# A change to a kernel

A Trainium2 kernel in raw Bass for eight cores. Each change is traced through the code before it is run; then its result is given, and at the end why.

## The inputs

From the reference program:

~~~python
kernel_name = 'mk_conv_seq_d1_conv_nchw256_8d740e'
_drawn_inputs = setup_inputs
def setup_inputs(seed: int = 0):
    np.random.seed(seed)
    _w = jnp.asarray
    def _rec_inputs():
        import jax
        import jax.numpy as jnp
        _gk = jax.random.key(seed)
        x = -0.0002091 + 1 * jax.random.normal(jax.random.fold_in(_gk, 1), (32, 256, 56, 56), jnp.float32)
        return x
    x = _rec_inputs()
    def _L0_conv_setup():
        import jax, jax.numpy as jnp
        import numpy as np
        B, C, H, W = (32, 256, 56, 56)
        WS = 7
        NH = 4
        DH = 64
        CMID = 256
        EPS = 1e-05
        def _depthwise(x, w):
            return jax.lax.conv_general_dilated(x, w, window_strides=(1, 1), padding='SAME', feature_group_count=x.shape[1], dimension_numbers=('NCHW', 'OIHW', 'NCHW'))
        key = jax.random.key(seed)
        ks = jax.random.split(key, 12)
        return {'x': jax.random.normal(ks[0], (B, C, H, W), jnp.float32), 'bn_gamma': jnp.ones((C,), jnp.float32), 'bn_beta': jnp.zeros((C,), jnp.float32), 'bn_mean': jnp.zeros((C,), jnp.float32), 'bn_var': jnp.ones((C,), jnp.float32), 'w_qk': jax.random.normal(ks[1], (2 * C, C), jnp.float32) * 0.05, 'w_v': jax.random.normal(ks[2], (CMID, C), jnp.float32) * 0.05, 'w_conv3': jax.random.normal(ks[3], (CMID, 1, 3, 3), jnp.float32) * 0.1, 'w_conv5': jax.random.normal(ks[4], (CMID, 1, 5, 5), jnp.float32) * 0.1, 'w_conv7': jax.random.normal(ks[5], (CMID, 1, 7, 7), jnp.float32) * 0.1, 'attn_w': jax.random.uniform(ks[6], (1, CMID, 1, 1), jnp.float32), 'c3_w': jax.random.uniform(ks[7], (1, CMID, 1, 1), jnp.float32), 'c5_w': jax.random.uniform(ks[8], (1, CMID, 1, 1), jnp.float32), 'c7_w': jax.random.uniform(ks[9], (1, CMID, 1, 1), jnp.float32), 'w_proj': jax.random.normal(ks[10], (C, CMID), jnp.float32) * 0.05}
    _L0_conv_all = _L0_conv_setup()
    _L0_conv_in = {k: v for k, v in _L0_conv_all.items() if k in ('bn_gamma', 'bn_beta', 'bn_mean', 'bn_var', 'w_qk', 'w_v', 'w_conv3', 'w_conv5', 'w_conv7', 'attn_w', 'c3_w', 'c5_w', 'c7_w', 'w_proj', )}
    del _L0_conv_all
    return {
        "x": x,
        "L0_conv_bn_gamma": _L0_conv_in["bn_gamma"],
        "L0_conv_bn_beta": _L0_conv_in["bn_beta"],
        "L0_conv_bn_mean": _L0_conv_in["bn_mean"],
        "L0_conv_bn_var": _L0_conv_in["bn_var"],
        "L0_conv_w_qk": _L0_conv_in["w_qk"],
        "L0_conv_w_v": _L0_conv_in["w_v"],
        "L0_conv_w_conv3": _L0_conv_in["w_conv3"],
        "L0_conv_w_conv5": _L0_conv_in["w_conv5"],
        "L0_conv_w_conv7": _L0_conv_in["w_conv7"],
        "L0_conv_attn_w": _L0_conv_in["attn_w"],
        "L0_conv_c3_w": _L0_conv_in["c3_w"],
        "L0_conv_c5_w": _L0_conv_in["c5_w"],
        "L0_conv_c7_w": _L0_conv_in["c7_w"],
        "L0_conv_w_proj": _L0_conv_in["w_proj"],
    }
def setup_inputs(seed=0):
    import zlib
    import numpy as np
    out = dict(_drawn_inputs(seed))
    spreads = {'L0_conv_bn_gamma': (1.0, 0.2),
     'L0_conv_bn_beta': (0.0, 0.1),
     'L0_conv_bn_mean': (0.0, 0.1),
     'L0_conv_bn_var': (1.0, 0.2)}
    factors = {}
    for name, (base, spread) in spreads.items():
        noise = np.random.default_rng([zlib.crc32(name.encode()), seed]).standard_normal(out[name].shape)
        drawn = base * np.exp(spread * noise) if base else spread * noise
        out[name] = jnp.asarray(drawn.astype(out[name].dtype))
    for name, factor in factors.items():
        out[name] = (out[name] * factor).astype(out[name].dtype)
    return out
~~~

## The kernel

This version passes the check below. Parts that the changes do not touch are left out, as marked.

~~~python
from contextlib import ExitStack
import concourse.bass as bass
from concourse import mybir
ALU = mybir.AluOpType
ACT = mybir.ActivationFunctionType
F32 = mybir.dt.float32
F16 = mybir.dt.float16
AX_X = mybir.AxisListType.X
NCORES = 8
P = 128
WS = 7
T = WS * WS
DH = 64
EPS = 1e-5
def window_attention_block(nc, x, w_qk_t, w_v_t, w_proj_t, bn, taps_in, out):
    B, C, HW = x.shape
    H = W = 56
    N1, N2 = H // WS, W // WS
    KC = C // P
    ROW = N2 * T
    PAD = ROW + DH - T
    PAIRS = N2 // 2
    CP = P
    T2 = 2 * T
    BANK = 512
    WB = BANK // P
    NW = N1 * N2
    CB = BANK // NW
    CSTEPS = CP // (2 * CB)
    YW = 4
    SCALE = float(DH) ** -0.5
    G2 = 13
    UP = 64.0
    UP_OUT = 8.0
    PASSES = ((0, 0), (0, 1), (1, 0))
    NP = len(PASSES)
    QUARTERS = ((0, 0), (1, 1), (0, 1), (1, 0))
    TAP_GROUPS = -(-T // WB)
    WARM_UP = 28
    ctx = ExitStack()
    with ctx:
        def sb(name, shape, dt=F32):
            return ctx.enter_context(nc.sbuf_tensor(name, shape, dt))
        def sem(name):
            return ctx.enter_context(nc.semaphore(name))
        ps = ctx.enter_context(nc.psum_tensor("ps", [P, 8, BANK], F32))
        QKB, VB, SB, OB = 0, 2, 4, 6
        QK_ORDER = (2, 3, 0, 1)
        CONVB, CONVB_LAST = (QKB, SB, QKB, SB, OB, QKB, OB, SB), (QKB, SB, VB, QKB, SB, VB, OB, SB)
        CTB = (OB, QKB)
        def conv_banks(i):
            return CONVB if i + 1 < B else CONVB_LAST
        xb = sb("xb", [P, 2, KC, HW])
        xf = sb("xf", [P, 2, KC, ROW])
        xn = sb("xn", [P, 2, 2, KC, N2, DH], F16)
        q = sb("q", [P, 2, KC, PAD], F16)
        k = sb("k", [P, 2, KC, ROW], F16)
        kd_flat = sb("kd", [P, 2 * KC * 2 * ROW], F16)
        vc = sb("vc", [P, NW * CP])
        O = sb("O", [P, 2, N1, ROW])
        taps = sb("taps", [P, 2 * CP * T2 + P - T2], F16)
        Pn = sb("Pn", [P, PAIRS, KC, 2, T])
        ph = sb("ph", [P, 2, 2, PAIRS // 2, KC, 2, DH], F16)
        pt = sb("pt", [P, 2, 2 * PAIRS * KC // 2, P], F16)
        xc_flat = sb("xc", [P, 2 * 2 * 2 * ROW], F16)
        mx = sb("mx", [P, 2, N2])
        sm = sb("sm", [P, 2, N2])
        rs = sb("rs", [P, 2, N2])
        wqk = sb("wqk", [P, 2, KC, 2 * C], F16)
        wv = sb("wv", [P, 2, KC, 2, CP], F16)
        wp = sb("wp", [P, 2, 2, C], F16)
        ident = sb("ident", [P, P])
        zero = sb("zero", [P, 1])
        bnp = sb("bnp", [P, 4, KC])
        bna = sb("bna", [P, 5, KC])
        consts = sb("consts", [P, 2, KC])
# ... lines 77 to 80 left out
        kd_rows = kd_flat[:].rearrange("p (e u o t) -> p e u o t", u=2, o=KC, e=2)
        xc = xc_flat[:].rearrange("p (u r e t) -> p u r e t", u=2, r=2, e=2)
        NS, NF = WS * G2 * WS, 2 * C
# ... lines 84 to 87 left out
        def staged(n, parts=P):
            used[0] += n
            return stage[0:parts, used[0] - n:used[0]]
        NQ, NV = KC * 2 * C, KC * 2 * CP
        w_in = staged(NQ + NV + 2 * C)
        NK = KC * (T + 25 + 9 + 3) + 2
# ... lines 94 to 128 left out
        x_second = sem("x_second_rows_loaded")
        x_loaded = sem("x_loaded")
        stored = sem("stored")
        xf_ready = sem("xf_ready")
        xn_hi = sem("xn_hi")
        xn_lo = sem("xn_lo")
        qk_done = sem("qk_done")
        qk_hi = sem("qk_hi")
        qk_lo = sem("qk_lo")
        k_spread = sem("k_spread")
        v_done = sem("v_done")
        v_hi = sem("v_hi")
        v_lo = sem("v_lo")
        s_done = sem("s_done")
        max_ready = sem("max_ready")
        s_read = sem("s_read")
        exp_ready = sem("exp_ready")
        sum_ready = sem("sum_ready")
        rec_ready = sem("rec_ready")
# ... lines 148 to 161 left out
        proj_done = sem("proj_done")
        res_done = sem("res_done")
        R1, R2, R4 = N1, 2 * N1, 4 * N1
        C2 = 2 * CSTEPS
        XC_POOL = 5
        XC_VECTOR = N1 - XC_POOL
        def xc_pool(i):
            return XC_POOL if i + 1 < B else 0
        x_v = x.rearrange("b (k p) n -> b p k n", p=P)
        out_v = out.rearrange("b (k p) n -> b p k n", p=P)
        def rows_of(t, lo, hi, a=slice(0, WS)):
            return t.rearrange("p (a i w) -> p a i w", a=WS, i=N1)[:, a, lo:hi]
        EARLY, LATE = 2 * KC, KC
        def pixels(t, r):
            v = t.rearrange("p (a i b j) -> p i j a b", a=WS, i=N1, b=WS, j=N2)
            return v[:, r]
        def tokens(t):
            return t.rearrange("p (j t) -> p j t", t=T)
        Pw = Pn[:, :, :, :, 0:T].rearrange("p (b r) o e k -> p b (r o e) k", b=2)
        S = ps[:, SB:SB + 2, 0:ROW].rearrange("p b (g k) -> p b g k", k=T)
        vq = vc[:].bitcast(F16).rearrange("p (u x c y) -> p u x c y", u=2, x=NW // YW, y=YW)
        conv = vc[0:T2].rearrange("p (h x c y) -> p h x c y", h=2, x=NW // YW, y=YW // 2)
        tap_cols = taps[:, 0:2 * CP * T2].rearrange("p (u c k) -> p u c k", u=2, c=CP)
        taps_f32 = taps[:].bitcast(F32)
        TAP_WORDS = (2 * CP * T2 + P - T2) // 2
        DVE_CLEARS, ACT_CLEARS = TAP_WORDS // 8, 2 * (TAP_WORDS // 8)
        CLEAR = TAP_WORDS // 16
        def qk_parts(u, g):
            src = ps[:, (QKB, QKB + 1, VB, VB + 1)[g], 0:ROW]
            h = QK_ORDER[g]
            return (q[:, u, h, 0:ROW] if h < KC else k[:, u, h - KC]), src
        def wqk_half(half, u):
            n = slice((1 - half) * C, (2 - half) * C)
            return wqk[:, u, :, n], w_in[:, 0:NQ].rearrange("p (k n) -> p k n", k=KC)[:, :, n]
        def window(n):
            return divmod(n, YW)
        def v_parts(u, r, b):
            x0 = (r % N1 * N2 + b * WB) // YW
            bank = (VB if r == N1 else QKB) + b
            return [(vq[:, u, x0 + x],
                     ps[:, bank, x * YW * CP:(x + 1) * YW * CP].rearrange("p (y c) -> p c y", y=YW))
                    for x in range(WB // YW)]
        def v_head(u, n, ob):
            x, y = window(n)
            return vq[:, u, x, ob * DH:(ob + 1) * DH, y]
        def p_split(u, b):
            return ph[:, b, u, :, :, :, 0:T].rearrange("p r o e k -> p (r o e) k")
        def conv_part(i, s, b):
            cps = slice((2 * s + b) * CB, (2 * s + b + 1) * CB)
            return conv[:, :, :, cps], ps[0:T2, conv_banks(i)[s] + b].rearrange("p (n h x y) -> p h x n y", n=CB, h=2, y=YW // 2)
        def tap_part(g, u, e):
            n = min(WB, T - g * WB)
            return (tap_cols[DH * e:DH * e + T, u, :, T * e + g * WB:T * e + g * WB + n],
                    ps[DH * e:DH * e + T, SB + u, 0:n * P].rearrange("p (k c) -> p c k", k=n))
        TAPS_BY_ROW = (0, 0, 2, 4, 6, 8, 10, 12, TAP_GROUPS)
        SCORES_BY_ROW = (0, 8, 12)
        SHIFT_ROWS, SUM_ROWS = (2, 3), (5, 6)
        CONV_BEFORE, CONV_BEFORE_LAST = 2, 3
        LOAD_ROWS, STORE_ROWS = range(2, 2 + EARLY), range(2 + EARLY, 2 + EARLY + KC)
        HALF = N1 // 2
        STORES = 2 * KC
        TAPS_IN_ROW = [range(*TAPS_BY_ROW[r:r + 2]) for r in range(N1)]
        block = ctx.enter_context(nc.Block())
        @block.sync
        def _(sp):
            def load(n, kc, lo, hi, a=slice(0, WS)):
                sp.dma_start(rows_of(xb[:, n % 2, kc], lo, hi, a),
                             rows_of(x_v[n][:, kc], lo, hi, a)).then_inc(x_loaded, 16)
            def store(n, kc, lo, hi):
                sp.dma_start(rows_of(out_v[n][:, kc], lo, hi), rows_of(xb[:, n % 2, kc], lo, hi)).then_inc(stored, 16)
            sp.dma_start(bnp[:], bn).then_inc(bn_loaded, 16)
            for kc in range(KC):
                sp.dma_start(rows_of(xb[:, 0, kc], 0, 1), rows_of(x_v[0][:, kc], 0, 1)).then_inc(x_first, 16)
            sp.dma_start(w_in[:, 0:NQ], w_qk_t).then_inc(wqk_loaded, 16)
            sp.dma_start(k_in, taps_in).then_inc(loads, 16)
            sp.dma_start(w_in[:, NQ:NQ + NV], w_v_t).then_inc(wv_loaded, 16)
            for kc in range(KC):
                sp.dma_start(rows_of(xb[:, 0, kc], 1, 4), rows_of(x_v[0][:, kc], 1, 4)).then_inc(x_second, 16)
            def spread_k(i, r):
                sp.wait_ge(qk_lo, i * R4 + 4 * r + KC)
                for e in range(2):
                    p = slice(DH * e, DH * (e + 1))
                    sp.dma_start(kd_rows[p, e], k[p]).then_inc(k_spread, 16)
            def turn_p(i, r):
                for b in range(2):
                    sp.wait_ge(p_lo, i * R2 + 2 * r + b + 1)
                    if r or i:
                        sp.wait_ge(pv_done, i * R1 + r)
                    sp.dma_start_transpose(pt[:, b], ph[:, b].rearrange("p u r o e k -> p (u r o e k)")).then_inc(
                        p_turned, 16)
            spread_k(0, 0)
            sp.dma_start(w_in[:, NQ + NV:], w_proj_t).then_inc(wp_loaded, 16)
            for kc in range(KC):
                sp.dma_start(rows_of(xb[:, 0, kc], 4, N1), rows_of(x_v[0][:, kc], 4, N1)).then_inc(x_loaded, 16)
            for i in range(B):
                for r in range(1, N1 + 1):
                    if i + 1 < B and r in LOAD_ROWS:
                        sp.wait_ge(s_done, i * R2 + 2 * r)
                        if i and r == LOAD_ROWS[0]:
                            sp.wait_ge(stored, (i * STORES - KC) * 16)
                        kc, part = divmod(r - LOAD_ROWS[0], 2)
                        load(i + 1, kc, 0, HALF, (slice(0, WS // 2), slice(WS // 2, WS))[part])
                    elif i and r in STORE_ROWS:
                        sp.wait_ge(s_done, i * R2 + 2 * r)
                        store(i - 1, r - STORE_ROWS[0], HALF, N1)
                    if r < N1 or i + 1 < B:
                        spread_k(i, r)
                    if i == 0 or r > 1:
                        turn_p(i, r - 1)
                if i + 1 < B:
                    if i:
                        sp.wait_ge(stored, i * STORES * 16)
                    for kc in range(KC):
                        load(i + 1, kc, HALF, N1)
                    sp.wait_ge(res_done, (i + 1) * R2 + 2 * HALF)
                    for kc in range(KC):
                        store(i, kc, 0, HALF)
                    turn_p(i, N1)
            last, cuts = B - 1, (0, 5, N1)
            for lo, hi in zip(cuts, cuts[1:]):
                for kc in range(KC):
                    sp.wait_ge(res_done, B * R2 + 2 * (hi - 1) + kc + 1)
                    sp.dma_start(rows_of(out_v[last][:, kc], lo, hi),
                                 rows_of(xb[:, last % 2, kc], lo, hi)).then_inc(stored, 16)
            sp.wait_ge(stored, (last * STORES + KC * (len(cuts) - 1)) * 16)
        @block.gpsimd
        def _(pool):
# ... lines 289 to 295 left out
            nc.gpsimd.memset(xn[:].rearrange("p u b k j t -> p (u b k j) t")[:, :, T:], 0.0).then_inc(pads_zero, 1)
            nc.gpsimd.memset(q[:].rearrange("p u o t -> p (u o) t")[:, :, ROW:], 0.0).then_inc(pads_zero, 1)
            nc.gpsimd.memset(kd_flat[:].bitcast(F32), 0.0).then_inc(pads_zero, 1)
            nc.gpsimd.memset(ph[:].rearrange("p b u r o e k -> p (b u r o e) k")[:, :, T:], 0.0).then_inc(pads_zero, 1)
            R = WS // 2
# ... lines 301 to 307 left out
            def merge_taps():
                steps = [3]
                pool.wait_ge(loads, 16)
                def then(ins):
                    steps[0] += 1
                    ins.then_inc(pool_chain, 1)
                    pool.wait_ge(pool_chain, steps[0])
                def weight(w, n):
                    flat = w.rearrange("p o a b -> p o (a b)")
                    then(nc.gpsimd.tensor_tensor(flat, flat, cw[:, n].unsqueeze(2).broadcast_to(list(flat.shape)),
                                                 ALU.mult))
# ... lines 319 to 325 left out
                one = w7[:, :, WS // 2, WS // 2]
                nc.gpsimd.tensor_tensor(one, one, ones[:].broadcast_to([P, KC]), ALU.add).then_inc(weff_ready, 1)
            def clear_taps(lo, hi):
                for at in range(lo, hi, CLEAR):
                    m = nc.gpsimd.memset(taps_f32[:, at:min(at + CLEAR, hi)], 0.0)
                m.then_inc(taps_zero, 1)
# ... lines 332 to 336 left out
            def split_xn(i, r):
                if r >= 2:
                    pool.wait_ge(v_done, i * R2 + 2 * (r - 1))
                    pool.wait_ge(qk_done, i * R4 + 4 * (r - 1))
                pool.wait_ge(xf_ready, KC * (i * R1 + r + 1))
                whole = xf[:, r % 2].rearrange("p k (j t) -> p k j t", t=T)
                high, low = (xn[:, u, r % 2, :, :, 0:T] for u in range(2))
                nc.gpsimd.tensor_tensor(high, whole, ones[:].unsqueeze(2).unsqueeze(3).broadcast_to([P, KC, N2, T]),
                                        ALU.mult).then_inc(xn_hi, 1)
                pool.wait_ge(xn_hi, i * R1 + r)
                nc.gpsimd.tensor_tensor(low, whole, high, ALU.subtract).then_inc(xn_lo, 1)
            def normalise_p(i, r):
                for b in range(2):
                    pool.wait_ge(rec_ready, i * R2 + 2 * r + b + 1)
                    nc.gpsimd.tensor_tensor(Pw[:, b], Pw[:, b], rs[:, b].unsqueeze(2).broadcast_to([P, N2, T]),
                                            ALU.mult).then_inc(p_ready, 1)
            def p_low(i, r):
                for b in range(2):
                    pool.wait_ge(p_hi, i * R2 + 2 * r + b + 1)
                    nc.gpsimd.tensor_tensor(p_split(1, b), Pw[:, b], p_split(0, b), ALU.subtract).then_inc(p_lo, 1)
            def xc_low(i, r):
                for b in range(2 if r < xc_pool(i) else 1):
                    t = slice(b * WB * T, (b + 1) * WB * T)
                    pool.wait_ge(xc_hi, i * R2 + 2 * r + b + 1)
                    nc.gpsimd.tensor_tensor(xc[:, 1, r % 2, :, t], O[:, :, r, t], xc[:, 0, r % 2, :, t],
                                            ALU.subtract).then_inc(xc_lo, 1)
# ... lines 363 to 380 left out
        def _(pe):
            def transpose_weff():
                pe.wait_ge(weff_ready, 1)
                for ob in range(KC):
                    m = nc.tensor.transpose(ps[0:T, SB, ob * P:(ob + 1) * P],
                                            w7[:, ob].rearrange("p a b -> p (a b)"), ident[:])
                m.then_inc(weff_t_done, 1)
            def build_taps(r, g):
# ... lines 389 to 394 left out
                for k in range(g * WB, min(g * WB + WB, T)):
                    a, b = k // WS, k % WS
                    for u in range(2):
                        for e in range(2):
                            to = ps[DH * e:DH * e + T, SB + u, (k % WB) * P:(k % WB + 1) * P]
                            m = nc.tensor.matmul(to.rearrange("p (o d) -> p o d", d=DH),
                                                 shift[:, b, WS - 1 - a:2 * WS - 1 - a].rearrange("p a b -> p (a b)"),
                                                 weff[:, u, :, e], start=True, stop=True)
                m.then_inc(taps_done, 1)
            def project_qk(i, r, groups):
                pe.wait_ge(xn_lo, i * R1 + r + 1)
                for g in groups:
                    if r and g < 2:
                        pe.wait_ge(v_lo, i * R2 + 2 * (r - 1) + g + 1)
                    elif r == 1:
                        pe.wait_ge(res_done, (i + 1) * R2)
                    if r and g >= 2:
                        pe.wait_ge(qk_lo, i * R4 + 4 * (r - 1) + g + 1)
                    h = QK_ORDER[g]
                    for n, (u, v) in enumerate(PASSES):
                        for kc in range(KC):
                            m = nc.tensor.matmul(tokens(qk_parts(0, g)[1]), wqk[:, u, kc, h * P:(h + 1) * P],
                                                 xn[:, v, r % 2, kc, :, 0:T], start=(n == 0 and kc == 0),
                                                 stop=(n == NP - 1 and kc == KC - 1))
                    m.then_inc(qk_done, 1)
            def project_v(i, r, b):
                pe.wait_ge(xn_lo, i * R1 + r + 1)
                pe.wait_ge(qk_lo, i * R4 + 4 * r + b + 1 + (KC if r == N1 else 0))
                bank = (VB if r == N1 else QKB) + b
                for j in range(b * WB, (b + 1) * WB):
                    for n, (u, v) in enumerate(PASSES):
                        for kc in range(KC):
                            for e in range(2):
                                m = nc.tensor.matmul(ps[DH * e:DH * (e + 1), bank, j % WB * CP:(j % WB + 1) * CP],
                                                     xn[:, u, r % 2, kc, j], wv[:, v, kc, e],
                                                     start=(n == 0 and kc == 0), stop=(n == NP - 1 and kc == KC - 1))
                m.then_inc(v_done, 1)
            def scores_start(i, r):
                pe.wait_ge(qk_lo, i * R4 + 4 * (r + 1))
                pe.wait_ge(k_spread, (i * R1 + r + 1) * 2 * 16)
                if i == 0 and r == 0:
                    pe.wait_ge(weff_lo, 1)
                if i == 0 and r < N1:
                    pe.wait_ge(taps_hi, TAPS_BY_ROW[r + 1])
                    pe.wait_ge(taps_lo, TAPS_BY_ROW[r + 1])
            def scores(i, r, g):
                p, ob, w = g // 4, g // 2 % 2, g % 2
                t = (2 * p + w) * T
                b, s = p // 2, (p % 2 * KC + ob) * T2
                if r and g % N2 == 0:
                    pe.wait_ge(s_read, i * R2 + 2 * (r - 1) + b + 1)
                for n, (u, v) in enumerate(PASSES):
                    m = nc.tensor.matmul(tokens(ps[DH * w:DH * (w + 1), SB + b, s:s + T2]), q[:, u, ob, t:t + DH],
                                         kd[:, v, ob, :, 2 * p + w], start=(n == 0), stop=(n == NP - 1))
                if g % N2 == N2 - 1:
                    m.then_inc(s_done, 1)
            def all_scores(i, r):
                scores_start(i, r)
                for g in range(2 * N2):
                    scores(i, r, g)
            def attend(i, r):
                pe.wait_ge(p_turned, (i * R1 + r + 1) * 2 * 16)
                pe.wait_ge(v_lo, i * R2 + 2 * (r + 1))
                if r:
                    pe.wait_ge(o_read, i * R2 + 2 * r)
                for j in range(N2):
                    for n, (u, v) in enumerate(PASSES):
                        for e, ob in QUARTERS:
                            rows = slice(DH * e, DH * (e + 1))
                            g, at = j // 2 % 2 * KC + ob, j % 2 * DH
                            m = nc.tensor.matmul(ps[DH * ob:DH * (ob + 1), OB + e, j * T:(j + 1) * T],
                                                 v_head(u, r * N2 + j, ob)[rows],
# ... lines 467 to 469 left out
            def convolve_bank(i, s, b):
# ... lines 471 to 479 left out
                elif first in (QKB, VB) and i + 1 < B:
                    pe.wait_ge(qk_lo, (i + 1) * R4 + 4 * (first == VB) + 2 * (first == QKB))
                elif first == OB:
                    pe.wait_ge(o_read, (i + 1) * R2)
# ... lines 484 to 491 left out
            def convolve(i, steps):
                for s in steps:
                    for b in range(2):
                        convolve_bank(i, s, b)
            def transpose_conv(i, r):
                if r == 0:
                    pe.wait_ge(conv_read, (i + 1) * CSTEPS)
                    pe.wait_ge(conv_read_b, (i + 1) * CSTEPS)
                for j in range(N2):
                    if r >= 2 and j % WB == 0:
                        pe.wait_ge(xcs_ready, i * R2 + 2 * (r - 2) + j // WB + 1)
                    x, y = window(r * N2 + j)
                    m = nc.tensor.transpose(ps[:, CTB[r % 2] + j // WB, j % WB * T2:(j % WB + 1) * T2],
                                            conv[:, y // 2, x, :, y % 2], ident[0:T2, 0:T2])
                    if j % WB == WB - 1:
                        m.then_inc(ct_done, 1)
            def project_out(i, r):
# ... lines 509 to 514 left out
                for ob in range(KC):
                    if r:
                        pe.wait_ge(res_done, (i + 1) * R2 + 2 * (r - 1) + ob + 1)
                    elif i + 1 < B:
                        pe.wait_ge(v_lo, (i + 1) * R2 + ob + 1)
                    for n, (u, v) in enumerate(PASSES):
                        for e in range(2):
# ... lines 522 to 579 left out
        def _(act):
# ... lines 581 to 587 left out
            def normalise(i, r, halves=range(KC)):
                image = i + r // N1
                if image == 0 and r == 0:
                    act.wait_ge(x_first, 16 * KC)
                elif image == 0 and r == 1:
                    act.wait_ge(x_second, 16 * KC)
                elif image == 0 and r == 4:
                    act.wait_ge(x_loaded, 16 * KC)
                elif r == N1:
                    act.wait_ge(x_loaded, (image * (EARLY + LATE)) * 16)
                elif image and r == HALF:
                    act.wait_ge(x_loaded, (KC + image * (EARLY + LATE)) * 16)
                if r >= 2:
                    act.wait_ge(xn_lo, i * R1 + r - 1)
                for kc in halves:
                    nc.scalar.activation(
                        xf[:, r % 2, kc].rearrange("p (j a b) -> p j a b", a=WS, b=WS),
                        pixels(xb[:, image % 2, kc], r % N1), ACT.Identity,
                        bias=bna[:, 3, kc:kc + 1], scale=bna[:, 2, kc:kc + 1]).then_inc(xf_ready, 1)
            def qk_high(i, r, groups):
                if r and 0 in groups:
                    act.wait_ge(s_done, i * R2 + 2 * r)
                for g in groups:
                    act.wait_ge(qk_done, i * R4 + 4 * r + g + 1)
                    nc.scalar.mul(*qk_parts(0, g), 1.0 / UP).then_inc(qk_hi, 1)
            def v_high(i, r, banks=range(2)):
                for b in banks:
                    if r == N1 and b == 0:
                        act.wait_ge(ct_done, i * R2 + 2)
                    act.wait_ge(v_done, i * R2 + 2 * r + b + 1)
                    for dst, src in v_parts(0, r, b):
                        m = nc.scalar.mul(dst, src, 1.0 / UP)
                    m.then_inc(v_hi, 1)
            def exponentials(i, r, halves=range(2)):
                for b in halves:
                    act.wait_ge(s_read, i * R2 + 2 * r + b + 1)
                    nc.scalar.activation(Pw[:, b], Pw[:, b], ACT.Exp, scale=SCALE).then_inc(exp_ready, 1)
            def p_high(i, r):
                for b in range(2):
                    act.wait_ge(p_ready, i * R2 + 2 * r + b + 1)
                    if r or i:
                        act.wait_ge(p_turned, (i * R1 + r) * 2 * 16)
                    nc.scalar.copy(p_split(0, b), Pw[:, b]).then_inc(p_hi, 1)
            def read_o(i, r):
                act.wait_ge(pv_done, i * R1 + r + 1)
                for e in range(2):
                    nc.scalar.mul(O[:, e, r], ps[:, OB + e, 0:ROW], aw[:, e:e + 1]).then_inc(o_read, 1)
            def read_conv(i, s):
                if s == 0:
                    act.wait_ge(pv_done, (i + 1) * R1)
                act.wait_ge(conv_done, i * C2 + 2 * s + 1)
                nc.scalar.mul(*conv_part(i, s, 0), 1.0 / (UP * UP_OUT)).then_inc(conv_read, 1)
            def xc_high(i, r):
                if r >= 2:
                    act.wait_ge(proj_done, i * R2 + 2 * (r - 1))
                for b in range(2):
                    act.wait_ge(xcs_ready, i * R2 + 2 * r + b + 1)
                    t = slice(b * WB * T, (b + 1) * WB * T)
                    nc.scalar.copy(xc[:, 0, r % 2, :, t], O[:, :, r, t]).then_inc(xc_hi, 1)
            def read_taps(g):
                act.wait_ge(taps_done, g + 1)
                for e in range(2):
                    m = nc.scalar.copy(*tap_part(g, 0, e))
                m.then_inc(taps_hi, 1)
            normalise(0, 0)
            act.wait_ge(wqk_loaded, 16)
            for half in range(2):
                nc.scalar.mul(*wqk_half(half, 0), UP).then_inc(wqk_hi, 1)
            act.wait_ge(wv_loaded, 16)
            nc.scalar.mul(wv[:, 0].rearrange("p k e n -> p (k e n)"), w_in[:, NQ:NQ + NV], UP).then_inc(weights_hi, 1)
            act.wait_ge(shift_drawn, 1)
            nc.scalar.copy(shift, shift_f32).then_inc(shift_ready, 1)
# ... lines 660 to 663 left out
            act.wait_ge(weff_t_done, 1)
            nc.scalar.mul(weff_flat[:, 0], ps[0:T, SB, 0:C], UP).then_inc(weff_hi, 1)
            act.wait_ge(loads, 16)
            nc.scalar.mul(aw[:], aw_in, 1.0 / UP_OUT).then_inc(aw_ready, 1)
            v_high(0, 0)
            normalise(0, 2)
            for i in range(B):
                ahead = i + 1 < B
                for r in range(1, N1 + 1):
                    taps_here = TAPS_IN_ROW[r] if i == 0 and r < N1 else ()
                    if i == 0 or r > 1:
                        exponentials(i, r - 1)
                    if r < N1 or ahead:
                        qk_high(i, r, (0, 1))
                    if i == 0 and r == 1:
                        act.wait_ge(taps_zero, 4)
                    if r < N1 and (ahead or r + 2 < N1):
                        normalise(i, r + 2, (0,))
                    if i == 0 or r > 1:
                        p_high(i, r - 1)
                    for g in taps_here[0:1]:
                        read_taps(g)
                    if r < N1 or ahead:
                        qk_high(i, r, (2, 3))
                    for g in taps_here[1:]:
                        read_taps(g)
                    if r >= 2:
                        read_o(i, r - 2)
                    if i == 0 and r == 1:
                        act.wait_ge(wp_loaded, 16)
                        nc.scalar.mul(wp[:, 0].rearrange("p e n -> p (e n)"), w_in[:, NQ + NV:],
                                      UP_OUT).then_inc(weights_hi, 1)
                    if r < N1:
                        v_high(i, r, (0,))
                        v_high(i, r, (1,))
                        if ahead or r + 2 < N1:
                            normalise(i, r + 2, (1,))
                for s in (0, 1):
                    read_conv(i, s)
                read_o(i, N1 - 1)
                for s in range(2, CSTEPS):
                    read_conv(i, s)
                if ahead:
                    v_high(i, N1, (0,))
                xc_high(i, 0)
# ... lines 709 to 719 left out
        def _(dve):
            steps = [0]
            def then(ins):
                steps[0] += 1
                ins.then_inc(chain, 1)
                dve.wait_ge(chain, steps[0])
# ... lines 726 to 729 left out
            dve.wait_ge(bn_loaded, 16)
            nc.vector.tensor_tensor(vare, var, consts[:, 0], ALU.add).then_inc(var_ready, 1)
            nc.vector.memset(taps_f32[:, 0:DVE_CLEARS], 0.0).then_inc(taps_zero, 1)
            dve.wait_ge(root_ready, 1)
            then(nc.vector.reciprocal(tmp, root))
# ... lines 735 to 739 left out
            then(nc.vector.tensor_tensor(tmp, mean, scale, ALU.mult))
            nc.vector.tensor_tensor(bias, beta, tmp, ALU.subtract).then_inc(bn_ready, 1)
            def low(dst, whole, scale, high):
                return nc.vector.scalar_tensor_tensor(out=dst, in0=whole, scalar=scale, in1=high, op0=ALU.mult,
                                                      op1=ALU.subtract)
            def weights_low(n):
                w, cols, up = ((wv, slice(NQ, NQ + NV), UP), (wp, slice(NQ + NV, NQ + NV + 2 * C), UP_OUT))[n]
                dve.wait_ge(weights_hi, n + 1)
                names = "abc"[:len(w.shape) - 2]
                flat = f"p {' '.join(names)} -> p ({' '.join(names)})"
                low(w[:, 1].rearrange(flat), w_in[:, cols], up, w[:, 0].rearrange(flat)).then_inc(weights_lo, 1)
            whole = xf[:, 0].rearrange("p k (j t) -> p k j t", t=T)
            high0, low0 = (xn[:, u, 0, :, :, 0:T] for u in range(2))
            dve.wait_ge(ident_ready, 1)
            for kc in range(KC):
                dve.wait_ge(xf_ready, kc + 1)
                then(nc.vector.tensor_tensor(high0[:, kc], whole[:, kc],
                                             ones[:].unsqueeze(2).broadcast_to([P, N2, T]), ALU.mult))
                m = nc.vector.tensor_tensor(low0[:, kc], whole[:, kc], high0[:, kc], ALU.subtract)
            m.then_inc(xn_lo, 1)
            for half in range(2):
                dve.wait_ge(wqk_hi, half + 1)
                high, w = wqk_half(half, 0)
                low(wqk_half(half, 1)[0], w, UP, high).then_inc(wqk_lo, 1)
            nc.vector.memset(sm[:], 0.0).then_inc(res_done, R2)
            def qk_low(i, r, groups):
                for g in groups:
                    dve.wait_ge(qk_hi, i * R4 + 4 * r + g + 1)
                    low(*qk_parts(1, g), 1.0 / UP, qk_parts(0, g)[0]).then_inc(qk_lo, 1)
            def v_low(i, r, banks=range(2)):
                for b in banks:
                    dve.wait_ge(v_hi, i * R2 + 2 * r + b + 1)
                    for (dst, src), (high, _) in zip(v_parts(1, r, b), v_parts(0, r, b)):
                        m = low(dst, src, 1.0 / UP, high)
                    m.then_inc(v_lo, 1)
            def softmax_shift(i, r, halves=range(2)):
                for b in halves:
                    n = i * R2 + 2 * r + b + 1
                    dve.wait_ge(s_done, n)
                    nc.vector.tensor_reduce(mx[:, b], S[:, b], AX_X, ALU.max).then_inc(max_ready, 1)
                    dve.wait_ge(max_ready, n)
                    if r or i:
                        dve.wait_ge(p_lo, n - 2)
                    nc.vector.tensor_tensor(Pw[:, b], S[:, b], mx[:, b].unsqueeze(2).broadcast_to([P, N2, T]),
                                            ALU.subtract).then_inc(s_read, 1)
            def softmax_sum(i, r, halves=range(2)):
                for b in halves:
                    n = i * R2 + 2 * r + b + 1
                    dve.wait_ge(exp_ready, n)
                    nc.vector.tensor_reduce(sm[:, b], Pw[:, b], AX_X, ALU.add).then_inc(sum_ready, 1)
                    dve.wait_ge(sum_ready, n)
                    nc.vector.reciprocal(rs[:, b], sm[:, b]).then_inc(rec_ready, 1)
            def read_conv(i, s):
                if s == 0:
                    dve.wait_ge(pv_done, (i + 1) * R1)
                dve.wait_ge(conv_done, i * C2 + 2 * s + 2)
                dst, src = conv_part(i, s, 1)
                nc.vector.tensor_scalar(dst, src, 1.0 / (UP * UP_OUT), None, ALU.mult).then_inc(conv_read_b, 1)
            def combine(i, r):
                if r == 0:
                    dve.wait_ge(o_read, (i + 1) * R2)
                for b in range(2):
                    dve.wait_ge(ct_done, i * R2 + 2 * r + b + 1)
                    t = slice(b * WB * T, (b + 1) * WB * T)
                    o = O[:, :, r, t].rearrange("p e (j q) -> p e j q", q=T)
                    nc.vector.tensor_tensor(
                        o, ps[:, CTB[r % 2] + b, 0:WB * T2].rearrange("p (j e q) -> p e j q", j=WB, e=2), o,
                        ALU.add).then_inc(xcs_ready, 1)
            def xc_low(i, r):
                t = slice(WB * T, 2 * WB * T)
                dve.wait_ge(xc_hi, i * R2 + 2 * r + 2)
                nc.vector.tensor_tensor(xc[:, 1, r % 2, :, t], O[:, :, r, t], xc[:, 0, r % 2, :, t],
                                        ALU.subtract).then_inc(xc_lo_b, 1)
            def residual(i, r):
                for ob in range(KC):
                    dve.wait_ge(proj_done, i * R2 + 2 * r + ob + 1)
                    px = pixels(xb[:, i % 2, ob], r)
                    nc.vector.tensor_tensor(px, ps[:, VB + ob, 0:ROW].rearrange("p (j a b) -> p j a b", a=WS, b=WS),
                                            px, ALU.add).then_inc(res_done, 1)
            def read_taps(g):
                dve.wait_ge(taps_done, g + 1)
                for e in range(2):
                    m = nc.vector.tensor_copy(*tap_part(g, 1, e))
                m.then_inc(taps_lo, 1)
            weights_low(0)
            qk_low(0, 0, (0, 1))
            qk_low(0, 0, (2, 3))
            dve.wait_ge(weff_hi, 1)
            low(weff_flat[:, 1], ps[0:T, SB, 0:C], UP, weff_flat[:, 0]).then_inc(weff_lo, 1)
            v_low(0, 0)
            softmax_shift(0, 0)
            for i in range(B):
                ahead = i + 1 < B
                for r in range(1, N1 + 1):
                    taps_here = TAPS_IN_ROW[r] if i == 0 and r < N1 else ()
                    if i == 0 or r > 1:
                        softmax_sum(i, r - 1)
# ... lines 837 to 871 left out
def kernel(x, L0_conv_bn_gamma, L0_conv_bn_beta, L0_conv_bn_mean, L0_conv_bn_var, L0_conv_w_qk, L0_conv_w_v,
# ... lines 873 to 878 left out
    B, C, H, W = x.shape
    KC = C // P
    BC = B // NCORES
    def halves(a):
        a = np.asarray(a)
        return np.ascontiguousarray(np.moveaxis(a.reshape(KC, P, *a.shape[1:]), 0, 1))
# ... lines 885 to 900 left out
    args = [nc.dram_tensor(f"in_{n}", a.shape, mybir.dt.from_np(a.dtype), kind="ExternalInput").ap()
            for n, a in arrays.items()]
    out = nc.dram_tensor("out_x", (BC, C, H * W), F32, kind="ExternalOutput").ap()
# ... lines 904 to 909 left out
~~~

## The check

Each version is built for the chip and then run in the instruction-level simulator with its race detector on. The run must end, and the outputs must be finite and agree with the reference within bounds. A version can fail by a data race, a semaphore race, a deadlock, NaN or inf, wrong values, a read of memory that it has not written, or a refusal by the build. The simulator fills memory that was never written with NaN and refuses most reads of bytes that still belong to an earlier tile.

## Change 1, to the kernel above

~~~diff
--- before.py
+++ after.py
@@ -21,7 +21,8 @@
     PAD = ROW + DH - T
     PAIRS = N2 // 2
     CP = P
-    T2 = 2 * T
+    T1 = T + 1
+    T2 = 2 * T1
     BANK = 512
     WB = BANK // P
     NW = N1 * N2
@@ -54,7 +55,6 @@
         xf = sb("xf", [P, 2, KC, ROW])
         xn = sb("xn", [P, 2, 2, KC, N2, DH], F16)
         q = sb("q", [P, 2, KC, PAD], F16)
-        k = sb("k", [P, 2, KC, ROW], F16)
         kd_flat = sb("kd", [P, 2 * KC * 2 * ROW], F16)
         vc = sb("vc", [P, NW * CP])
         O = sb("O", [P, 2, N1, ROW])
@@ -135,7 +135,6 @@
         qk_done = sem("qk_done")
         qk_hi = sem("qk_hi")
         qk_lo = sem("qk_lo")
-        k_spread = sem("k_spread")
         v_done = sem("v_done")
         v_hi = sem("v_hi")
         v_lo = sem("v_lo")
@@ -173,8 +172,10 @@
             return t.rearrange("p (a i w) -> p a i w", a=WS, i=N1)[:, a, lo:hi]
         EARLY, LATE = 2 * KC, KC
         def pixels(t, r):
-            v = t.rearrange("p (a i b j) -> p i j a b", a=WS, i=N1, b=WS, j=N2)
+            v = t.rearrange("p (a i b j) -> p i a b j", a=WS, i=N1, b=WS, j=N2)
             return v[:, r]
+        def in_pixel_order(t):
+            return t.rearrange("p (j a b) -> p a b j", a=WS, b=WS)
         def tokens(t):
             return t.rearrange("p (j t) -> p j t", t=T)
         Pw = Pn[:, :, :, :, 0:T].rearrange("p (b r) o e k -> p b (r o e) k", b=2)
@@ -186,10 +187,13 @@
         TAP_WORDS = (2 * CP * T2 + P - T2) // 2
         DVE_CLEARS, ACT_CLEARS = TAP_WORDS // 8, 2 * (TAP_WORDS // 8)
         CLEAR = TAP_WORDS // 16
+        def qk_psum(g):
+            return ps[:, (QKB, QKB + 1, VB, VB + 1)[g], 0:ROW]
         def qk_parts(u, g):
-            src = ps[:, (QKB, QKB + 1, VB, VB + 1)[g], 0:ROW]
-            h = QK_ORDER[g]
-            return (q[:, u, h, 0:ROW] if h < KC else k[:, u, h - KC]), src
+            src, h = qk_psum(g), QK_ORDER[g]
+            if h < KC:
+                return [(q[:, u, h, 0:ROW], src)]
+            return [(kd_rows[DH * e:DH * (e + 1), e, u, h - KC], src[DH * e:DH * (e + 1)]) for e in range(2)]
         def wqk_half(half, u):
             n = slice((1 - half) * C, (2 - half) * C)
             return wqk[:, u, :, n], w_in[:, 0:NQ].rearrange("p (k n) -> p k n", k=KC)[:, :, n]
@@ -211,7 +215,7 @@
             return conv[:, :, :, cps], ps[0:T2, conv_banks(i)[s] + b].rearrange("p (n h x y) -> p h x n y", n=CB, h=2, y=YW // 2)
         def tap_part(g, u, e):
             n = min(WB, T - g * WB)
-            return (tap_cols[DH * e:DH * e + T, u, :, T * e + g * WB:T * e + g * WB + n],
+            return (tap_cols[DH * e:DH * e + T, u, :, T1 * e + g * WB:T1 * e + g * WB + n],
                     ps[DH * e:DH * e + T, SB + u, 0:n * P].rearrange("p (k c) -> p c k", k=n))
         TAPS_BY_ROW = (0, 0, 2, 4, 6, 8, 10, 12, TAP_GROUPS)
         SCORES_BY_ROW = (0, 8, 12)
@@ -237,11 +241,6 @@
             sp.dma_start(w_in[:, NQ:NQ + NV], w_v_t).then_inc(wv_loaded, 16)
             for kc in range(KC):
                 sp.dma_start(rows_of(xb[:, 0, kc], 1, 4), rows_of(x_v[0][:, kc], 1, 4)).then_inc(x_second, 16)
-            def spread_k(i, r):
-                sp.wait_ge(qk_lo, i * R4 + 4 * r + KC)
-                for e in range(2):
-                    p = slice(DH * e, DH * (e + 1))
-                    sp.dma_start(kd_rows[p, e], k[p]).then_inc(k_spread, 16)
             def turn_p(i, r):
                 for b in range(2):
                     sp.wait_ge(p_lo, i * R2 + 2 * r + b + 1)
@@ -249,7 +248,6 @@
                         sp.wait_ge(pv_done, i * R1 + r)
                     sp.dma_start_transpose(pt[:, b], ph[:, b].rearrange("p u r o e k -> p (u r o e k)")).then_inc(
                         p_turned, 16)
-            spread_k(0, 0)
             sp.dma_start(w_in[:, NQ + NV:], w_proj_t).then_inc(wp_loaded, 16)
             for kc in range(KC):
                 sp.dma_start(rows_of(xb[:, 0, kc], 4, N1), rows_of(x_v[0][:, kc], 4, N1)).then_inc(x_loaded, 16)
@@ -257,6 +255,8 @@
                 for r in range(1, N1 + 1):
                     if i + 1 < B and r in LOAD_ROWS:
                         sp.wait_ge(s_done, i * R2 + 2 * r)
+                        if r == LOAD_ROWS[0]:
+                            sp.wait_ge(x_loaded, (KC + i * (EARLY + LATE)) * 16)
                         if i and r == LOAD_ROWS[0]:
                             sp.wait_ge(stored, (i * STORES - KC) * 16)
                         kc, part = divmod(r - LOAD_ROWS[0], 2)
@@ -264,8 +264,6 @@
                     elif i and r in STORE_ROWS:
                         sp.wait_ge(s_done, i * R2 + 2 * r)
                         store(i - 1, r - STORE_ROWS[0], HALF, N1)
-                    if r < N1 or i + 1 < B:
-                        spread_k(i, r)
                     if i == 0 or r > 1:
                         turn_p(i, r - 1)
                 if i + 1 < B:
@@ -413,7 +411,7 @@
                     h = QK_ORDER[g]
                     for n, (u, v) in enumerate(PASSES):
                         for kc in range(KC):
-                            m = nc.tensor.matmul(tokens(qk_parts(0, g)[1]), wqk[:, u, kc, h * P:(h + 1) * P],
+                            m = nc.tensor.matmul(tokens(qk_psum(g)), wqk[:, u, kc, h * P:(h + 1) * P],
                                                  xn[:, v, r % 2, kc, :, 0:T], start=(n == 0 and kc == 0),
                                                  stop=(n == NP - 1 and kc == KC - 1))
                     m.then_inc(qk_done, 1)
@@ -431,7 +429,6 @@
                 m.then_inc(v_done, 1)
             def scores_start(i, r):
                 pe.wait_ge(qk_lo, i * R4 + 4 * (r + 1))
-                pe.wait_ge(k_spread, (i * R1 + r + 1) * 2 * 16)
                 if i == 0 and r == 0:
                     pe.wait_ge(weff_lo, 1)
                 if i == 0 and r < N1:
@@ -440,11 +437,11 @@
             def scores(i, r, g):
                 p, ob, w = g // 4, g // 2 % 2, g % 2
                 t = (2 * p + w) * T
-                b, s = p // 2, (p % 2 * KC + ob) * T2
+                b, s = p // 2, (p % 2 * KC + ob) * 2 * T
                 if r and g % N2 == 0:
                     pe.wait_ge(s_read, i * R2 + 2 * (r - 1) + b + 1)
                 for n, (u, v) in enumerate(PASSES):
-                    m = nc.tensor.matmul(tokens(ps[DH * w:DH * (w + 1), SB + b, s:s + T2]), q[:, u, ob, t:t + DH],
+                    m = nc.tensor.matmul(tokens(ps[DH * w:DH * (w + 1), SB + b, s:s + 2 * T]), q[:, u, ob, t:t + DH],
                                          kd[:, v, ob, :, 2 * p + w], start=(n == 0), stop=(n == NP - 1))
                 if g % N2 == N2 - 1:
                     m.then_inc(s_done, 1)
@@ -601,7 +598,7 @@
                     act.wait_ge(xn_lo, i * R1 + r - 1)
                 for kc in halves:
                     nc.scalar.activation(
-                        xf[:, r % 2, kc].rearrange("p (j a b) -> p j a b", a=WS, b=WS),
+                        in_pixel_order(xf[:, r % 2, kc]),
                         pixels(xb[:, image % 2, kc], r % N1), ACT.Identity,
                         bias=bna[:, 3, kc:kc + 1], scale=bna[:, 2, kc:kc + 1]).then_inc(xf_ready, 1)
             def qk_high(i, r, groups):
@@ -609,7 +606,9 @@
                     act.wait_ge(s_done, i * R2 + 2 * r)
                 for g in groups:
                     act.wait_ge(qk_done, i * R4 + 4 * r + g + 1)
-                    nc.scalar.mul(*qk_parts(0, g), 1.0 / UP).then_inc(qk_hi, 1)
+                    for dst, src in qk_parts(0, g):
+                        m = nc.scalar.mul(dst, src, 1.0 / UP)
+                    m.then_inc(qk_hi, 1)
             def v_high(i, r, banks=range(2)):
                 for b in banks:
                     if r == N1 and b == 0:
@@ -687,7 +686,8 @@
                         qk_high(i, r, (2, 3))
                     for g in taps_here[1:]:
                         read_taps(g)
-                    if r >= 2:
+                    late_o = len(taps_here) > 0
+                    if r >= 2 and not late_o:
                         read_o(i, r - 2)
                     if i == 0 and r == 1:
                         act.wait_ge(wp_loaded, 16)
@@ -696,6 +696,8 @@
                     if r < N1:
                         v_high(i, r, (0,))
                         v_high(i, r, (1,))
+                        if r >= 2 and late_o:
+                            read_o(i, r - 2)
                         if ahead or r + 2 < N1:
                             normalise(i, r + 2, (1,))
                 for s in (0, 1):
@@ -765,7 +767,9 @@
             def qk_low(i, r, groups):
                 for g in groups:
                     dve.wait_ge(qk_hi, i * R4 + 4 * r + g + 1)
-                    low(*qk_parts(1, g), 1.0 / UP, qk_parts(0, g)[0]).then_inc(qk_lo, 1)
+                    for (dst, src), (high, _) in zip(qk_parts(1, g), qk_parts(0, g)):
+                        m = low(dst, src, 1.0 / UP, high)
+                    m.then_inc(qk_lo, 1)
             def v_low(i, r, banks=range(2)):
                 for b in banks:
                     dve.wait_ge(v_hi, i * R2 + 2 * r + b + 1)
@@ -803,7 +807,7 @@
                     t = slice(b * WB * T, (b + 1) * WB * T)
                     o = O[:, :, r, t].rearrange("p e (j q) -> p e j q", q=T)
                     nc.vector.tensor_tensor(
-                        o, ps[:, CTB[r % 2] + b, 0:WB * T2].rearrange("p (j e q) -> p e j q", j=WB, e=2), o,
+                        o, ps[:, CTB[r % 2] + b, 0:WB * T2].rearrange("p (j e q) -> p e j q", j=WB, e=2)[:, :, :, 0:T], o,
                         ALU.add).then_inc(xcs_ready, 1)
             def xc_low(i, r):
                 t = slice(WB * T, 2 * WB * T)
@@ -814,8 +818,7 @@
                 for ob in range(KC):
                     dve.wait_ge(proj_done, i * R2 + 2 * r + ob + 1)
                     px = pixels(xb[:, i % 2, ob], r)
-                    nc.vector.tensor_tensor(px, ps[:, VB + ob, 0:ROW].rearrange("p (j a b) -> p j a b", a=WS, b=WS),
-                                            px, ALU.add).then_inc(res_done, 1)
+                    nc.vector.tensor_tensor(px, in_pixel_order(ps[:, VB + ob, 0:ROW]), px, ALU.add).then_inc(res_done, 1)
             def read_taps(g):
                 dve.wait_ge(taps_done, g + 1)
                 for e in range(2):
~~~

### Trace

1. The diff, in order.
- `T1 = T + 1 = 50`, `T2 = 100` (was 98): shapes of taps, conv, identity slices and the `CTB` banks.
- `k` and `k_spread` go.
- `pixels` yields (a, b, j), and `in_pixel_order` gives the matching view of `xf` and PSUM.
- `qk_psum` is new. `qk_parts` returns a list: one q pair, or two k pairs aimed at `kd_rows`.
- `tap_part` starts at column `T1 * e`.
- `spread_k` and its calls go from SP. SP gains an `x_loaded` wait at row 2.
- `project_qk` uses `qk_psum`; `scores_start` loses the `k_spread` wait; `scores` spells out `2 * T`.
- `normalise` and `residual` use the new pixel order.
- `qk_high` and `qk_low` loop, with one increment per group.
- ACT's `read_o` moves behind `v_high` in rows with taps.
- `combine` slices `0:T` of a 50-wide axis.

2. Space. `taps` grows from 25118 to 25628 halves, +1020 bytes. `k` frees 2·2·392·2 = 3136 bytes. SBUF use shrinks, and taps still bitcasts evenly into 12814 words.

3. Tap clears. `DVE_CLEARS` = 1601, `ACT_CLEARS` = 3202, `CLEAR` = 800. The pool loop increments `taps_zero` once per call, so the target of 4 does not depend on the size. The calls to `clear_taps` are left out. The new columns 49 and 99 of each channel are written by nothing but these clears.

4. Tap columns. For e=0, g=12 the last column is 48; for e=1 it is 50+48 = 98, under 100. Row ranges 0..48 and 64..112 are unchanged. Do conv rows 49 and 99 hold garbage? A zero tap column times finite v gives 0. `convolve_bank` is partly left out; `taps` keeps `P - T2` = 28 trailing columns, enough for a 128-wide stationary at the last channel. `conv_part` reads `ps[0:T2]` and writes `vc[0:T2]`, both 100 partitions, so `transpose_conv` reads written rows.

5. `transpose_conv` and `combine`. Each output is 128 × 100 and starts at 0, 100, 200, 300, ending at 400 of 512 words in one bank. The identity slice is 100 × 100. `combine` views (j=4, e=2, q=50), permutes to (e, j, q) and takes 49, matching `o` [P, 2, 4, 49]. Columns 0..48 and 50..98 are the two tap halves. It closes.

6. Scores. s goes 0, 98, 196, 294, ending at 392, as the view `S` over `0:ROW` needs. Left as `T2`, these would have shifted; `2 * T` keeps them.

7. Pixel order. Source strides for (a, b, j) are 448, 8, 1; `xf` strides are 7, 1, 49. Both views are [P, 7, 7, 8] and map element (a, b, j) to token a·7+b of window j, the old mapping. In `residual` the PSUM input is the only PSUM tensor, and `px` has the same shape.

8. Direct writes of `kd`. Group 0 has h = 2, so `kd_rows[0:64, 0, u, 0]` takes PSUM partitions 0..63 and `kd_rows[64:128, 1, u, 0]` takes 64..127. Shapes are [64, 392]. The old DMA wrote `kd_rows[p, e]` from `k[p]` with dims (u, o, t), the same destination. ACT and DVE can both read PSUM and write SBUF; DVE's `low` has one PSUM and one SBUF tensor, starting in the same quadrant.

9. Counts. `m.then_inc(qk_hi, 1)` fires once per group, on the second half-write. Does that cover the first? The Trainium skill's PSUM page calls the ScalarE and VectorE queues strict FIFO, and the increment sits on the last producing instruction. `qk_lo` still gains 4 a row, so `scores_start` at r=0 waits for 4, which covers both halves of both k groups.

10. Overwriting `kd` while PE reads it. `qk_high(i, r, (0, 1))` opens with `act.wait_ge(s_done, i * R2 + 2 * r)`. At i=0, r=1 that is 2, row 0 scores finished; at r=4 it is 8; at r=8 it is 16, the image's last row; at i=1, r=1 it is 18. DVE's low write follows `qk_hi`. No reader of the old row remains.

11. The first `kd` write against `memset(kd_flat...)`. Formerly SP wrote after `qk_lo` ≥ 2 and printed SP code had no `pads_zero` wait, so the memset was already ordered before `qk_lo` 2. Could that order enter only after ACT's write? Between `qk_hi` and `qk_lo`, `qk_low` shows only the wait on `qk_hi`, and DVE shows none between the `xn_lo` increment and `qk_low(0, 0, (0, 1))` except `wqk_hi` and those in `weights_low`. These are ACT increments, and the printed ones precede ACT's left-out lines 660 to 663. So the order must enter through `xn_lo`, PE before `qk_done`, or ACT before `qk_high`. All of these precede the new ACT write, unless an order came in between groups 0 and 1: there `qk_high` waits only for `qk_done`, and `project_qk` at r=0 has no wait between its groups.

12. SP without `spread_k`. Row-r loads and stores wait on `s_done` 2r, which implies `qk_lo` 4r, stronger than the previous `spread_k` wait of 4(r-1)+2. The w_proj DMA now goes out at once, into its own slice `NQ + NV:` of `w_in`, which ACT reads after `wp_loaded`. What backs `stage` is left out; the slices before it load unguarded as well. Rows 4..7 of image 0 also go early, into distinct pixels.

13. `x_loaded`. Could next-image loads fill ACT's wait of 32? The new wait at i=0, r=2 is 2·16 = 32, all loads so far. At i=1 it is 8·16 = 128, issued by then: 2+4+2. At i=2 it is 224. Each is reachable and keeps the ACT waits of 32 and 128 unambiguous. For ACT's wait of 96 at `normalise(0, 8)`, late loads come after `turn_p(0, 7)`, which needs `p_lo` 16, hence ACT's row 7 `p_high`, later than that wait.

14. Moved `read_o`. At i=0, rows 2..7 have taps, so it runs after `v_high(0, r)`; at row 8 `taps_here` is empty and it runs early. Each row is read once. Does PE reach `project_v(0, r)` without `read_o(r-2)`? That reading is needed by `attend(r-1)`. PE's loop is left out. ACT's iteration r reads only output r-2, and `turn_p(i, r-1)` waits for attend(r-2), which suggests attend(r-2) sits in iteration r; that needs `read_o(r-3)`, issued an iteration earlier. Nothing printed forms a cycle, though this order is not shown.

15. Weighing. No printed line gives a fault. The riskiest new access is the direct ACT write of `kd`, closed by `act.wait_ge(s_done, i * R2 + 2 * r)` for reuse. The residual doubts are a deadlock from the moved `read_o` and the left-out convolution lines. The forecast is a pass.

Verdict before the run: it passes the check (chance of passing: 85 in 100).

### Result

The version passed the check.

## Why change 1 passed

A near version failed with a semaphore race:

~~~text
SemaphoreRace: Activation (I-12686) waits for semaphore $129 x_loaded >= 32, which can be met by SP (I-61) (incremented it to 16), SP (I-62) (incremented it to 32) and also by SP (I-62) (incremented it to 32), SP (I-68) (incremented it to 48): on hardware the wait may pass after either.
~~~

From that version to this one:

~~~diff
--- before.py
+++ after.py
@@ -256,4 +256,6 @@
                     if i + 1 < B and r in LOAD_ROWS:
                         sp.wait_ge(s_done, i * R2 + 2 * r)
+                        if r == LOAD_ROWS[0]:
+                            sp.wait_ge(x_loaded, (KC + i * (EARLY + LATE)) * 16)
                         if i and r == LOAD_ROWS[0]:
                             sp.wait_ge(stored, (i * STORES - KC) * 16)
~~~

The place most easily broken is `act.wait_ge(x_loaded, 16 * KC)`, a wait for 32 that stands for the two DMAs of window rows 4 to 7 of image 0. SP's next increments of `x_loaded` come from the image-1 loads at `LOAD_ROWS[0]`, held by `s_done` >= 4. In the near version nothing shown ties that count to completion of the first two loads. Its message says that ACT's wait can be met by I-61 and I-62, or by I-62 and I-68. In the second case I-61 may not have landed.

The lines that differ, `if r == LOAD_ROWS[0]:` and `sp.wait_ge(x_loaded, (KC + i * (EARLY + LATE)) * 16)`, hold SP until 32 at i=0. I-68 is likely the first image-1 load, so it cannot help to meet ACT's 32. At i=1 the value is 128, which likewise covers all eight loads issued so far.

The rule, that only one set of increments may meet a wait, comes from the message. The DMA page supplies the hardware reason: completion is not FIFO per issuing engine.

The kernel before the change lacked the line. Likely its `k_spread` DMAs, issued on SP after the two loads and waited on by PE before `s_done`, gave the checker an order. That order was not run on the chip.

The trace in hindsight. The forecast was right. Step 13 decided it: it asked whether next-image loads could fill ACT's wait of 32 and closed that with the new SP wait. Its counts hold on recount: 32, 128 and 224, and 96 for `normalise(0, 8)`. It did not say that removing `spread_k` is what likely took away the earlier order. Step 11, on the memset of `kd`, argued around left-out ACT and DVE lines. Step 14 guessed where `attend` sits in PE's left-out loop. Step 4 rested on the partly left-out `convolve_bank`. The pass settles all three for the simulator: no race on `kd`, no deadlock from the moved `read_o`, and values within bounds. It settles none of them for a chip.

To carry over. When a change removes DMAs and their waits from a queue, recheck every semaphore shared by several loads on that queue: the increment of a later load that a wait does not count must be ordered after that wait, or after the increments that the wait counted, as a wait on the issuing engine that covers all the earlier ones does.
